# A change to a kernel

A Trainium2 kernel in raw Bass for eight cores. Each change is traced through the code before it is run; then its result is given, and at the end why.

## The inputs

From the reference program:

~~~python
kernel_name = 'mk_adaln_attn_ffn_d1_seqx_r8_202c52'
~~~

The reference program's inputs, by name, type and shape, before any split over the cores:

~~~text
x: float32 [32, 32, 256]
cond_2048: float32 [32, 256]
L0_cond_W_emb: float32 [256, 512]
L0_cond_b_emb: float32 [512]
L0_cond_g_norm: float32 [256]
L0_cond_W_qkv: float32 [256, 768]
L0_cond_g_q: float32 [16]
L0_cond_g_k: float32 [16]
L0_cond_W_out: float32 [256, 256]
L0_attn_w_qkv: float32 [768, 256]
L0_attn_b_qkv: float32 [768]
L0_attn_w_out: float32 [256, 256]
L0_attn_b_out: float32 [256]
L0_cond2_ada_w: float32 [256, 1536]
L0_cond2_ada_b: float32 [1536]
L0_cond2_qkv_w: float32 [256, 6144]
L0_cond2_qkv_b: float32 [6144]
L0_cond2_out_w: float32 [2048, 256]
L0_cond2_out_b: float32 [256]
L0_cond2_ffn_w1: float32 [256, 1024]
L0_cond2_ffn_b1: float32 [1024]
L0_cond2_ffn_w2: float32 [1024, 256]
L0_cond2_ffn_b2: float32 [256]
L0_ffn_w_gate_up: float32 [1408, 256]
L0_ffn_w_down: float32 [256, 704]
L0_ffn_norm_weight: float32 [256]
~~~

## The kernel

This version passes the check below. Parts that the changes do not touch are left out, as marked.

~~~python
from contextlib import ExitStack
import numpy as np
import concourse.bass as bass
from concourse import mybir
F32 = mybir.dt.float32
BF16 = mybir.dt.bfloat16
ALU = mybir.AluOpType
ACT = mybir.ActivationFunctionType
AX = mybir.AxisListType
CORES = 8
P = 128
NB, T, D = 32, 32, 256
B = NB // CORES
N = B * T
KD = D // P
H = 16
HD = D // H
QUAD = 32
NQ = P // QUAD
DH = 128
HG = 4
NG = H // HG
FF = 1024
KF = FF // P
F = 704
FH = F // 2
KB = (F + P - 1) // P
ROUND = 12582912.0
NEG = -1e30
LEAST = 1e-5
WARM_SET, EPS_SET, ONES_SET, ROUND_SET = 1, 3, 4, 5
VW = HD + 1
PACK1 = {"xT": KD * N, "cond": KD * B, "b_emb": 2 * KD, "g_norm": KD, "gq": 1, "gk": 1, "even": 1, "odd": 1,
         "b_qk2": 2 * KD, "b_out": KD}
ROWS = {"ada_b": 6 * D, "out_b": D, "ffn_b2": D, "norm_w": D}
PACK3 = {"qkv_b": 3 * H, "ffn_b1": KF}
ADA = 512
NA = 6 * D // ADA
def columns(pack):
    at, first = {}, 0
    for name, n in pack.items():
        at[name] = (first, first + n)
        first += n
    return at, first
AT1, N1 = columns(PACK1)
ATR, NR = columns(ROWS)
AT3, N3 = columns(PACK3)
SHAPES = {
# ... lines 49 to 53 left out
def build(nc, a, out):
    with ExitStack() as ctx:
        def sb(name, shape, dt=F32):
            return ctx.enter_context(nc.sbuf_tensor(name, shape, dt))
        sems = {}
        def sem(name):
            if name not in sems:
                sems[name] = ctx.enter_context(nc.semaphore(name))
            return sems[name]
        pack1, pack3 = sb("pack1", [P, N1]), sb("pack3", [P, N3])
        rows, b_v2 = sb("rows", [P, NR]), sb("b_v2", [1, D])
        def part(tile, at, name, k=None):
            t = tile[:, at[name][0]:at[name][1]]
            return t if k is None else t.rearrange("p (k n) -> p k n", k=k)
        xT, cond = part(pack1, AT1, "xT", KD), part(pack1, AT1, "cond", KD)
        b_emb, g_norm, gq, gk = (part(pack1, AT1, n) for n in ("b_emb", "g_norm", "gq", "gk"))
# ... lines 70 to 98 left out
        on, oT, o2T = sb("on", [P, D]), sb("oT", [P, KD, N]), sb("o2T", [P, KD, N])
# ... lines 100 to 124 left out
        qkv2_room = w_qkv2[:, :, :, :].rearrange("p c k n -> p (c k n)")
        rg, hid = qkv2_room[:, 0:F], qkv2_room[:, F:2 * F + 1]
        quant_used = KD * 2 * F + KB * D
        hq = quant_room[:, quant_used:quant_used + KB * P]
        hqT = quant_room[:, quant_used + KB * P:quant_used + 2 * KB * P].rearrange("p (k n) -> p k n", k=KB)
        ps = ctx.enter_context(nc.psum_tensor("ps", [P, 8, 512], F32))
        def bank(n, *shape, cols=512):
            t = ps[:, n, 0:cols]
            if len(shape) == 2:
                t = t.rearrange("p (a b) -> p a b", a=shape[0])
            if len(shape) == 3:
                t = t.rearrange("p (a b c) -> p a b c", a=shape[0], b=shape[1])
            return t
# ... lines 138 to 146 left out
        FOLD_BANKS = (2, 3)
# ... lines 148 to 153 left out
        def aT_by(g, h):
            return ps[:, 0 if g == NG - 1 and h >= HG // 2 else 7, h * N:(h + 1) * N]
        HF_BANKS = (0, 1, 2, 3, 6, 7)
        hf_ps, y4_ps = [bank(HF_BANKS[m % 6], cols=N) for m in range(KF)], [bank(4, cols=P), bank(5, cols=P)]
        xqT_ps = bank(5, cols=KD * N // 2).bitcast(BF16)
        gu_ps = [bank(c, cols=FH) for c in range(4)]
        HB = KB // 2
        hqT_ps = [bank(b, cols=HB * N // 2).bitcast(BF16).rearrange("p (k n) -> p k n", k=HB) for b in (6, 4)]
        down_ps = [bank(7, cols=P), bank(5, cols=P)]
        COLS = [slice(c * P, (c + 1) * P) for c in range(D // P)]
        def by_seq(t):
            return t.rearrange("p k (b t) -> p k b t", t=T)
        def heads(t, d=HD):
            return t.rearrange("p (h d) -> p h d", d=d)
# ... lines 168 to 196 left out
        def loaded(engine, name):
            engine.wait_ge(sem(name), 16)
        block = ctx.enter_context(nc.Block())
        @block.sync
        def _(sp):
            for name, dst, src in loads:
                sp.dma_start(dst, src).then_inc(sem(name), 16)
            sp.wait_ge(sem("result"), 1)
            sp.dma_start(out[:, COLS[0]], res[:, COLS[0]]).then_inc(sem("stored"), 16)
            sp.wait_ge(sem("stored"), 2 * 16)
        @block.gpsimd
        def _(pool):
            G = nc.gpsimd
# ... lines 210 to 256 left out
            for k in range(KD):
                G.tensor_scalar(xT[:, k, :], xT[:, k, :], b_out[:, k:k + 1], None, ALU.add).then_inc(sem("x_biased"), 1)
            loaded(pool, "in_rows")
            pool.wait_ge(sem("shift1_raw"), 1)
            G.tensor_tensor(shift1, shift1, ada_b[:, 0:D], ALU.add).then_inc(sem("mod_kept_shift1"), 1)
            G.tensor_scalar(nw[:, :], norm_w, 1.0, None, ALU.mult).then_inc(sem("nw_kept"), 1)
            pool.wait_ge(sem("mod_kept1"), 1)
            G.tensor_tensor(xg[:, :], gate1, out_b, ALU.mult).then_inc(sem("gate1_b"), 1)
# ... lines 265 to 275 left out
        def _(pe):
            mm, tr = nc.tensor.matmul, nc.tensor.transpose
            def accumulate(dst, pairs):
                for k, (w, m) in enumerate(pairs):
                    last = mm(dst, w, m, start=(k == 0), stop=(k == len(pairs) - 1))
                return last
            def keep_warm(n, b):
                for _ in range(n):
                    mm(ps[:, b, :], warm[:, :], warm[:, :].unsqueeze(1).broadcast_to([P, 4, P]), start=True, stop=True)
# ... lines 285 to 290 left out
            pe.wait_ge(sem("cond_spread"), 1)
            for c, name in enumerate(("in_w_scale", "in_w_shift")):
                loaded(pe, name)
                for m in range(KD):
# ... lines 295 to 315 left out
            def sum_queries():
                pe.wait_ge(sem("q_squared"), 1)
                for m in range(KD):
                    last = mm(qsum_ps[:, :, m, :], qsq[:, m, :], blk[:, 0:P:HD].rearrange("p (g r) -> p g r", r=2), start=True, stop=True)
                last.then_inc(sem("qsum_made"), 1)
            def ada(c, first, end):
                loaded(pe, f"in_ada{c}")
                for q in range(first, end, 2 if (end - first) % 2 == 0 else 1):
                    n = 2 * P if (end - first) % 2 == 0 else P
                    cols = slice(q * P, q * P + n)
                    dst = gate2_ps if c == 2 and q >= 2 else ada_ps[c][:, cols]
                    last = accumulate(dst, [(cond_rep[:, k, :], ada_w[:, c, k, cols]) for k in range(KD)])
                return last
            def fold(rr):
                accumulate(bank(FOLD_BANKS[rr], cols=D), [(w1_fold[:, k, rr * P:(rr + 1) * P], w_qkv2[:, K1, k, :]) for k in range(KD)]
                           ).then_inc(sem("fold_made"), 1)
            def scores(l):
                for half in range(2):
                    for b in range(B):
                        for k in range(KD):
                            for g in range(half * NQ // 2, (half + 1) * NQ // 2):
                                pair, seq = slice(g * QUAD, (g + 1) * QUAD), slice(b * T, (b + 1) * T)
                                last = mm(sc_ps[seq, g, k * 2 * T:(k + 1) * 2 * T], qT[pair, k, seq],
                                          kT2[pair, k, b, :, :].rearrange("p r t -> p (r t)"),
                                          start=(l == 1), stop=(l == 1 or k == KD - 1))
                    last.then_inc(sem(f"scores{l}"), 1)
                    if l == 1 and half == 0:
                        sum_queries()
            def head_out(l):
                pe.wait_ge(sem(f"vblk_made{l}"), B)
                pe.wait_ge(sem("vblk_set"), 2 * B)
                for n, t in enumerate((0, 2, 1, 3)):
                    if n % 2 == 0:
                        pe.wait_ge(sem(f"pT_made{l}"), n // 2 + 1)
                    for r in range(NQ):
                        h = NQ * t + r
                        k, g, e = h // 8, (h % 8) // 2, h % 2
                        last = mm(o_by[r * QUAD:(r + 1) * QUAD, t // 2 * B:(t // 2 + 1) * B, t % 2, :], pT[:, g * 4 + k * 2 + e, :],
                              vblk[l - 1][:, h, :, :], start=True, stop=True)
                last.then_inc(sem(f"o_made{l}"), 1)
# ... lines 356 to 404 left out
            def feature_major(n):
                for k in range(KD):
                    pe.wait_ge(sem(f"xmod_made{n}"), k + 1)
                    tr(xmT_ps[n][k], xmod[:, k * P:(k + 1) * P], ident[:, :]).then_inc(sem(f"xmT_made{n}"), 1)
            def project(g, c, dst, made):
                for h in range(HG):
                    last = accumulate(dst[:, h * N:(h + 1) * N],
                                      [(w_qkv[g][:, k, c, h * DH:(h + 1) * DH], xmT[:, k, :]) for k in range(KD)])
                last.then_inc(sem(made), 1)
# ... lines 414 to 430 left out
            def project_v(g):
                if g:
                    pe.wait_ge(sem("vh_kept"), g)
                else:
                    pe.wait_ge(sem("x1_kept"), 1)
                if g == 2:
                    pe.wait_ge(sem("wmean_made"), 1)
                accumulate(vh_ps, [(xmT[:, k, :], w_qkv[g][:, k, 2, :]) for k in range(KD)]).then_inc(sem("vh_made"), 1)
            def head_scores(g):
                pe.wait_ge(sem("kh_kept"), g + 1)
                pe.wait_ge(sem("qh_kept"), g + 1)
                if g:
                    pe.wait_ge(sem("hshifted"), g)
                for h in range(HG):
                    for b in range(B):
                        seq = slice(b * T, (b + 1) * T)
                        last = mm(hsc_ps[seq, h * T:(h + 1) * T], qh[g % 2][:, h, seq], kh[g % 2][:, h, seq],
                                  start=True, stop=True)
                last.then_inc(sem("hscores"), 1)
            def attend(g):
                pe.wait_ge(sem("vh_kept"), g + 1)
                pe.wait_ge(sem("hpT_made"), g + 1)
                if g:
                    pe.wait_ge(sem("aT_kept"), g)
                for h in range(HG):
                    last = mm(aT_by(g, h), vh[g % 2][:, h * DH:(h + 1) * DH], hpT[:, h, :], start=True, stop=True)
                    if g == NG - 1 and h == HG // 2 - 1:
                        last.then_inc(sem("aT_made"), 1)
                last.then_inc(sem("aT_made"), 1)
            def project_out(g):
                loaded(pe, f"in_w_out{2 * g // NG}")
                pe.wait_ge(sem("aT_kept"), g + 1)
                if g < NG - 1:
                    for h in range(HG):
                        n = g * HG + h
                        last = mm(y3_ps, aT[g % 2][:, h, :], w_out[:, n, :], start=(n == 0), stop=(n == H - HG - 1))
                    if g == NG - 2:
                        last.then_inc(sem("y3_made"), 1)
                    return
                for c in range(2):
                    for h in range(HG):
                        if c == 0 and h == HG // 2:
                            pe.wait_ge(sem("aT_kept"), g + 2)
                        last = mm(y3_last[c], aT[g % 2][:, h, :], w_out[:, g * HG + h, COLS[c]], start=(h == 0), stop=(h == HG - 1))
                    last.then_inc(sem("y3_last_made"), 1)
            ada(1, 2, 4).then_inc(sem("mod_made1"), 1)
            ada(2, 0, 1)
            def sizes_spread(j):
                pe.wait_ge(sem("wsum_made"), (2, 3)[j])
                if j == 0:
                    pe.wait_ge(sem("vh_kept"), 2)
                else:
                    pe.wait_ge(sem("qh_kept"), NG)
                cols = (slice(0, 2), slice(2, 3))[j]
                mm(wsum_ps[j], ones[:, :], wsum[:, cols], start=True, stop=True).then_inc(sem("wsum_spread"), 1)
            feature_major(1)
            ada(2, 1, 2).then_inc(sem("mod_made_scale2"), 1)
            project_qk(0)
            project_v(0)
            head_scores(0)
            for g in range(1, NG):
                if g == 2:
                    sizes_spread(0)
                project_qk(g)
                attend(g - 1)
                if g < NG - 1:
                    project_v(g)
                    head_scores(g)
                else:
                    head_scores(g)
                    project_v(g)
                project_out(g - 1)
            attend(NG - 1)
            project_out(NG - 1)
            ada(2, 2, 4).then_inc(sem("mod_made_gate2"), 1)
            sizes_spread(1)
            keep_warm(6, 7)
            feature_major(2)
            loaded(pe, "in_w_ff1")
            def forward(m, k):
                return mm(hf_ps[m], w_ff1[:, k, m * P:(m + 1) * P], xmT[:, k, :], start=(k == 0), stop=(k == KD - 1))
            pe.wait_ge(sem("xmT_kept2_0"), 1)
            forward(0, 0)
            forward(1, 0)
            pe.wait_ge(sem("xmT_kept2_1"), 1)
            for m in range(KF):
                if HF_BANKS[m % 6] == 3:
                    pe.wait_ge(sem("wmean_made"), 2)
                if HF_BANKS[m % 6] == 6:
                    pe.wait_ge(sem("mod_kept_gate2"), 1)
                if m >= len(HF_BANKS):
                    pe.wait_ge(sem("hT_kept"), m - len(HF_BANKS) + 1)
                if m >= 2:
                    forward(m, 0)
                forward(m, 1).then_inc(sem("hf_made"), 1)
            loaded(pe, "in_w_ff2")
            for c in range(2):
                for m in range(KF):
                    pe.wait_ge(sem("hT_kept"), m + 1)
                    last = mm(y4_ps[c], hT[:, m, :], w_ff2[:, m, COLS[c]], start=(m == 0), stop=(m == KF - 1))
                last.then_inc(sem("y4_made"), 1)
            keep_warm(9, 7)
            pe.wait_ge(sem("xq_made"), 1)
            for k in range(KD):
                last = tr(xqT_ps[:, k * N:(k + 1) * N], xq[:, k * P:(k + 1) * P], identb[:, :])
            last.then_inc(sem("xqT_made"), 1)
            pe.wait_ge(sem("wq_made"), 3)
            pe.wait_ge(sem("xqT_kept"), 1)
            for c in (0, 2, 1, 3):
                accumulate(gu_ps[c], [(xqT[:, k, :], wguq[:, k, c * FH:(c + 1) * FH]) for k in range(KD)]
                           ).then_inc(sem("gu_made"), 1)
            keep_warm(12, 7)
            pe.wait_ge(sem("zeros_set"), 2)
            for j in range(2):
                pe.wait_ge(sem("hq_made"), j + 1)
                for k in range(HB):
                    last = tr(hqT_ps[j][:, k, :], hq[:, (j * HB + k) * P:(j * HB + k + 1) * P], identb[:, :])
                last.then_inc(sem("hqT_made"), 1)
            for j in range(2):
                pe.wait_ge(sem("hqT_kept"), j + 1)
                for c in range(2):
                    for k in range(j * HB, (j + 1) * HB):
                        last = mm(down_ps[c], hqT[:, k, :], wdnq[:, k, COLS[c]], start=(k == 0), stop=(k == KB - 1))
                    if j == 1:
                        last.then_inc(sem("down_made"), 1)
        @block.scalar
        def _(act):
            f = nc.scalar.activation
            nc.scalar.preload_act_table_set("natural_log_exp_and_others")
            logs = []
            def inverse_root(dst, src, n, eps, made):
                logs.append(made)
                f(dst, src, ACT.Ln, bias=eps[:, :], scale=1.0 / n).then_inc(sem("logs_made"), 1)
                act.wait_ge(sem("logs_made"), len(logs))
                f(dst, dst, ACT.Exp, scale=-0.5).then_inc(sem(made), 1)
            act.wait_ge(sem("consts_set"), EPS_SET)
            loaded(act, "in_pack1")
            f(xsq[:, :, :], xT, ACT.Square).then_inc(sem("xsq_made"), 1)
            def fill_values(l, first, end):
                act.wait_ge(sem(f"v_made{l}"), 1)
                act.wait_ge(sem("vblk_zeroed"), 2)
                for b in range(first, end):
                    seq = slice(b * T, (b + 1) * T)
                    f(vblk[l - 1][seq, :, b, 0:HD], heads(v_ps[l - 1][seq, :]), ACT.Copy).then_inc(sem(f"vblk_made{l}"), 1)
            act.wait_ge(sem("ss_made"), 1)
            inverse_root(rstd0[:, :], ss_ps, D, eps6, "rstd0_made")
            for m in range(KD):
                act.wait_ge(sem("kT_made1"), m + 1)
                f(ksq[:, m, :], kT_ps[:, m, :], ACT.Square).then_inc(sem("k_squared"), 1)
            act.wait_ge(sem("ksum_made"), 2)
            inverse_root(kr[:, :, :], ksum_ps, HD, eps6, "kr_made")
            act.wait_ge(sem("qT_made1"), 1)
            f(qT[:, :, :], qT_ps, ACT.Copy).then_inc(sem("qT_kept1"), 1)
            act.wait_ge(sem("qT_kept1"), 1)
            f(qsq[:, :, :], qT[:, :, :], ACT.Square).then_inc(sem("q_squared"), 1)
            fill_values(1, 0, 2)
            act.wait_ge(sem("qsum_made"), 1)
            inverse_root(qr[:, :], qsum_ps.rearrange("p g k r -> p (g k r)"), HD, eps6, "qr_made")
            fill_values(1, 2, B)
            def exponentials(l, j, scale):
                if l == 1:
                    act.wait_ge(sem(f"scaled1_{j}"), 1)
                else:
                    act.wait_ge(sem("shifted2"), j + 1)
                half = slice(j * H // 2, (j + 1) * H // 2)
                f(pr[:, half, :], sc[:, half, :], ACT.Exp, scale=scale).then_inc(sem(f"exp{l}"), 1)
            def keep_fold(rr):
                act.wait_ge(sem("fold_made"), rr + 1)
                f(w_fold[:, rr, :], bank(FOLD_BANKS[rr], cols=D), ACT.Copy).then_inc(sem("fold_kept"), 1)
            for j in range(2):
                exponentials(1, j, 1.0)
            for rr in range(KD):
                keep_fold(rr)
            act.wait_ge(sem("shift1_made"), 1)
            f(shift1, ada_ps[0][:, 0:D], ACT.Copy).then_inc(sem("shift1_raw"), 1)
            act.wait_ge(sem("o2T_made"), 1)
            f(o2T[:, :, :], o2T_ps, ACT.Copy).then_inc(sem("o2T_kept"), 1)
            for k in range(KD):
                act.wait_ge(sem("q2T_made"), k + 1)
                last = f(qT[:, k, :], q2T_ps[k], ACT.Identity, bias=b_qk2[:, k:k + 1])
            last.then_inc(sem("qT_kept2"), 1)
            for j in range(2):
                exponentials(2, j, HD ** -0.5)
                fill_values(2, j, 2 * j + 1)
            def weight_size(j, w):
                f(sizes_room[j], w, ACT.Abs, accum_out=wsum[:, j:j + 1]).then_inc(sem("wsum_made"), 1)
            act.wait_ge(sem("mv1"), 1)
            inverse_root(rstd[:, 0:1], mv[:, 1:2], 1, eps6, "rstd1_made")
            act.wait_ge(sem("xm_made1"), 1)
            act.wait_ge(sem("xmT_made1"), 1)
            f(xmT[:, 0, :], xmT_ps[1][0], ACT.Copy).then_inc(sem("xmT_kept1_0"), 1)
            f(x1[:, :].rearrange("p (c n) -> p c n", c=2), y2_all, ACT.Copy).then_inc(sem("x1_kept"), 1)
            def keep_k(g):
                loaded(act, "in_pack3")
                if g >= 2:
                    act.wait_ge(sem("hscores"), g - 1)
                act.wait_ge(sem("kh_made"), g + 1)
                for h in range(HG):
                    n = H + g * HG + h
                    last = f(kh[g % 2][:, h, :], kh_ps[g % 2][:, h * N:(h + 1) * N], ACT.Identity, bias=qkv_b[:, n:n + 1])
                last.then_inc(sem("kh_kept"), 1)
            def keep_v(g):
                act.wait_ge(sem("vh_made"), g + 1)
                if g >= 2:
                    act.wait_ge(sem("aT_made"), g - 1)
                f(vh[g % 2][:, :], vh_ps, ACT.Copy).then_inc(sem("vh_kept"), 1)
            def head_exp(g):
                act.wait_ge(sem("hshifted"), g + 1)
                if g:
                    act.wait_ge(sem("hpT_made"), g)
                f(hpr[:, :, :], hsc[:, :, :], ACT.Exp, scale=DH ** -0.5).then_inc(sem("hexp"), 1)
            for g in range(NG):
                keep_k(g)
                if g == 1:
                    loaded(act, "in_wgu")
                    for k in range(KD):
                        weight_size(k, wgu[:, k, :])
                if g == 2:
                    loaded(act, "in_wdn")
                    weight_size(KD, wdn[:, :, :])
                if g < NG - 1:
                    keep_v(g)
                    head_exp(g)
                else:
                    head_exp(g)
                    keep_v(g)
            act.wait_ge(sem("mv2"), 1)
            inverse_root(rstd[:, 1:2], mv[:, 1:2], 1, eps6, "rstd2_made")
            nc.scalar.preload_act_table_set("gelu_and_others")
            for m in range(KF):
                act.wait_ge(sem("hf_made"), m + 1)
                f(hT[:, m, :], hf_ps[m], ACT.Gelu, bias=ffn_b1[:, m:m + 1]).then_inc(sem("hT_kept"), 1)
            nc.scalar.preload_act_table_set("sqrt_and_others")
            act.wait_ge(sem("xc_made"), 1)
            f(squares[:, COLS[0]], xc[:, COLS[0]], ACT.Square, accum_out=q8[:, 8:9]).then_inc(sem("ss3_made"), 1)
            act.wait_ge(sem("xc_made"), 2)
            f(squares[:, COLS[1]], xc[:, COLS[1]], ACT.Square, accum_out=q8[:, 0:1]).then_inc(sem("ss3_made"), 1)
            act.wait_ge(sem("ss3_made"), 2)
            act.wait_ge(sem("ss3_eps"), 1)
            f(q8[:, 0:1], q8[:, 0:1], ACT.Sqrt, bias=q8[:, 9:10], scale=LEAST ** 2 / D).then_inc(sem("std3_made"), 1)
            for j in range(2):
                act.wait_ge(sem("gu_made"), 2 * j + 1)
                f(rg[:, j * FH:(j + 1) * FH], gu_ps[j], ACT.Relu).then_inc(sem("relu_made"), 1)
            act.wait_ge(sem("relu_made"), 2)
            f(rg[:, FH:F], rg[:, FH:F], ACT.Square).then_inc(sem("relu_squared"), 1)
            act.wait_ge(sem("consts_set"), ROUND_SET)
            act.wait_ge(sem("hinv_made"), 1)
            f(hid[:, HB * P:F], hid[:, HB * P:F], ACT.Identity, bias=round_to[:, :], scale=q8[:, 3:4]).then_inc(sem("h_scaled1"), 1)
            act.wait_ge(sem("result"), 2)
            act.dma_start(out[:, COLS[1]], res[:, COLS[1]]).then_inc(sem("stored"), 16)
        @block.vector
        def _(dve):
            V = nc.vector
            at = {}
            def mark(name, step):
                at[name] = at["steps"] = at.get("steps", 0) + 1
            loaded(dve, "in_pack1")
            mark("gqk_made", V.tensor_tensor(kscale[:, 2:3], gq, gk, ALU.mult).then_inc(sem("vector_steps"), 1))
            V.tensor_scalar(bk2[:, 0, :], b_qk2[:, KD:2 * KD], even, None, ALU.mult)
            mark("bk2_made", V.tensor_scalar(bk2[:, 1, :], b_qk2[:, KD:2 * KD], odd, None, ALU.mult).then_inc(sem("vector_steps"), 1))
            dve.wait_ge(sem("vector_steps"), at["gqk_made"])
            V.tensor_scalar(kscale[:, 0:1], kscale[:, 2:3], even, HD ** -0.5, ALU.mult, ALU.mult)
            V.tensor_scalar(kscale[:, 1:2], kscale[:, 2:3], odd, HD ** -0.5, ALU.mult, ALU.mult).then_inc(sem("kscale_made"), 1)
            mark("b_scale_made", V.tensor_scalar(b_scale[:, :], b_emb[:, 0:KD], 1.0, None, ALU.add).then_inc(sem("vector_steps"), 1))
            dve.wait_ge(sem("rstd0_made"), 1)
            for k in range(KD):
                mark(f"xn_rms{k}", V.scalar_tensor_tensor(xn[:, k, :], xT[:, k, :], g_norm[:, k:k + 1], rstd0[:, :], ALU.mult, ALU.mult
                                                          ).then_inc(sem("vector_steps"), 1))
            dve.wait_ge(sem("mod1_made"), 1)
            for k in range(KD):
                dve.wait_ge(sem("vector_steps"), at[f"xn_rms{k}"])
                mark(f"xn_scaled{k}", V.scalar_tensor_tensor(xn[:, k, :], mod_ps[0][:, k, :], b_scale[:, k:k + 1], xn[:, k, :], ALU.add, ALU.mult
                                                             ).then_inc(sem("vector_steps"), 1))
            dve.wait_ge(sem("mod1_made"), 2)
            for k in range(KD):
                dve.wait_ge(sem("vector_steps"), at[f"xn_scaled{k}"])
                V.scalar_tensor_tensor(xn[:, k, :], mod_ps[1][:, k, :], b_emb[:, KD + k:KD + k + 1], xn[:, k, :], ALU.add, ALU.add
                                       ).then_inc(sem("xn_made"), 1)
            dve.wait_ge(sem("kscale_made"), 1)
            dve.wait_ge(sem("kr_made"), 1)
            for e in range(2):
                V.scalar_tensor_tensor(kT2[:, :, :, e, :], kT_ps.rearrange("p k (b t) -> p k b t", t=T), kscale[:, e:e + 1],
                                       by_seq(kr[:, :, :]), ALU.mult, ALU.mult).then_inc(sem("kT_kept1"), 1)
            def softmax(l):
                s = sc_ps.rearrange("p g (h t) -> p g h t", t=T)
                HALF = NQ // 2
                if l == 2:
                    dve.wait_ge(sem("exp1"), 2)
                for j in range(2):
                    hs = slice(j * H // 2, (j + 1) * H // 2)
                    dve.wait_ge(sem(f"scores{l}"), j + 1)
                    mark(f"max{l}", V.tensor_reduce(hmax[:, hs], s[:, j * HALF:(j + 1) * HALF], AX.X, ALU.max).then_inc(sem("vector_steps"), 1))
                    dve.wait_ge(sem("vector_steps"), at[f"max{l}"])
                    V.tensor_tensor(sc[:, hs, :].rearrange("p (g h) t -> p g h t", g=HALF), s[:, j * HALF:(j + 1) * HALF],
                                    hmax[:, hs].rearrange("p (g h) -> p g h", g=HALF).unsqueeze(3).broadcast_to([P, HALF, H // NQ, T]),
                                    ALU.subtract).then_inc(sem(f"shifted{l}"), 1)
                    if l == 1 and j == 1:
                        dve.wait_ge(sem("shifted1"), 2)
                        dve.wait_ge(sem("qr_made"), 1)
                        V.tensor_tensor(sc[:, hs, :], sc[:, hs, :], qr[:, hs].unsqueeze(2).broadcast_to([P, H // 2, T]), ALU.mult
                                        ).then_inc(sem("scaled1_1"), 1)
                for j in range(2):
                    hs = slice(j * H // 2, (j + 1) * H // 2)
                    dve.wait_ge(sem(f"exp{l}"), j + 1)
                    V.transpose(pT[:, hs, :].rearrange("p h t -> p (h t)"), pr[:, hs, :].rearrange("p h t -> p (h t)")
                                ).then_inc(sem(f"pT_made{l}"), 1)
                    if l == 2 and j == 0:
                        dve.wait_ge(sem("v_made2"), 1)
                        seq = slice((B - 1) * T, B * T)
                        V.tensor_copy(vblk[1][seq, :, B - 1, 0:HD], heads(v_ps[1][seq, :])).then_inc(sem("vblk_made2"), 1)
            def normalise(l):
                dve.wait_ge(sem(f"o_made{l}"), 1)
                mark(f"rinv_made{l}", V.reciprocal(rinv[:, :].rearrange("p (m s) -> p m s", s=2), o_by[:, :, :, HD]).then_inc(sem("vector_steps"), 1))
                dve.wait_ge(sem("vector_steps"), at[f"rinv_made{l}"])
                V.tensor_tensor(on[:, :].rearrange("p (m s d) -> p m s d", s=2, d=HD), o_by[:, :, :, 0:HD],
                                rinv[:, :].rearrange("p (m s) -> p m s", s=2).unsqueeze(3).broadcast_to([P, KD * B, 2, HD]), ALU.mult
                                ).then_inc(sem("on_made"), 1)
                dve.wait_ge(sem("on_made"), l)
                V.transpose(oT[:, :, :].rearrange("p k n -> p (k n)"), on[:, :]).then_inc(sem(f"oT_kept{l}"), 1)
            def keep_mod(cols, src, name):
                loaded(dve, "in_rows")
                dve.wait_ge(sem(f"mod_made{name}"), 1)
                V.tensor_tensor(mod[:, cols], src, ada_b[:, cols], ALU.add).then_inc(sem(f"mod_kept{name}"), 1)
            def keep_scale(scale, cols, src, made, name):
                loaded(dve, "in_rows")
                dve.wait_ge(sem(made), 1)
                mark(name, V.scalar_tensor_tensor(scale, src, 1.0, ada_b[:, cols], ALU.add, ALU.add).then_inc(sem("vector_steps"), 1))
            softmax(1)
            normalise(1)
            dve.wait_ge(sem("vector_steps"), at["bk2_made"])
# ... lines 761 to 769 left out
            def layer_norm(n, src, scale, shift):
                dve.wait_ge(sem("vector_steps"), at[f"stats{n}"])
                V.bn_aggr(mv[:, :], stats[:, :]).then_inc(sem(f"mv{n}"), 1)
                dve.wait_ge(sem(f"mv{n}"), 1)
                V.scalar_tensor_tensor(xm[:, :].rearrange("p (c n) -> p c n", c=2), src, mv[:, 0:1], scale.rearrange("p (c n) -> p c n", c=2),
                                       ALU.subtract, ALU.mult).then_inc(sem(f"xm_made{n}"), 1)
                dve.wait_ge(sem(f"xm_made{n}"), 1)
                dve.wait_ge(sem(f"rstd{n}_made"), 1)
                for cols in COLS:
                    V.scalar_tensor_tensor(xmod[:, cols], xm[:, cols], rstd[:, n - 1:n], shift[:, cols], ALU.mult, ALU.add
                                           ).then_inc(sem(f"xmod_made{n}"), 1)
            def keep_xmT(n, k):
                dve.wait_ge(sem(f"xmT_made{n}"), k + 1)
                V.tensor_copy(xmT[:, k, :], xmT_ps[n][k]).then_inc(sem(f"xmT_kept{n}_{k}"), 1)
# ... lines 784 to 786 left out
            dve.wait_ge(sem("vector_steps"), at["scale1_made"])
# ... lines 788 to 792 left out
            def keep_q(g):
                loaded(dve, "in_pack3")
                dve.wait_ge(sem("qh_made"), g + 1)
                if g >= 2:
                    dve.wait_ge(sem("hscores"), g - 1)
                V.tensor_tensor(qh[g % 2][:, :, :], qh_ps[g % 2].rearrange("p (h n) -> p h n", n=N),
                                qkv_b[:, g * HG:(g + 1) * HG].unsqueeze(2).broadcast_to([P, HG, N]), ALU.add
                                ).then_inc(sem("qh_kept"), 1)
            def soft_heads(g):
                s = hsc_ps.rearrange("p (h t) -> p h t", t=T)
                def by_head(t):
                    return t[:, :].unsqueeze(2).broadcast_to([P, HG, T])
                dve.wait_ge(sem("hscores"), g + 1)
                mark("hmax", V.tensor_reduce(hm[:, :], s, AX.X, ALU.max).then_inc(sem("vector_steps"), 1))
                dve.wait_ge(sem("vector_steps"), at["hmax"])
                if g:
# ... lines 809 to 812 left out
                dve.wait_ge(sem("vector_steps"), at["hsum"])
                mark("hinv", V.reciprocal(hi[:, :], hi[:, :]).then_inc(sem("vector_steps"), 1))
                dve.wait_ge(sem("vector_steps"), at["hinv"])
                mark("hprob", V.tensor_tensor(hpr[:, :, :], hpr[:, :, :], by_head(hi), ALU.mult).then_inc(sem("vector_steps"), 1))
                dve.wait_ge(sem("vector_steps"), at["hprob"])
# ... lines 818 to 825 left out
            def keep_a(g):
                parts = 2 if g == NG - 1 else 1
                n = HG // parts
                for j in range(parts):
                    dve.wait_ge(sem("aT_made"), g + 1 + j)
                    hs, first = slice(j * n, (j + 1) * n), 2 * H + g * HG + j * n
                    V.tensor_tensor(aT[g % 2][:, hs, :], ps[:, 0 if j else 7, j * n * N:(j + 1) * n * N].rearrange("p (h n) -> p h n", n=N),
                                    qkv_b[:, first:first + n].unsqueeze(2).broadcast_to([P, n, N]), ALU.add
                                    ).then_inc(sem("aT_kept"), 1)
            def unit(j):
                dve.wait_ge(sem("wsum_spread"), j + 1)
                if j == 0:
                    mark("wgu_sum0", V.tensor_copy(wstat[:, 2:3], wsum_ps[0][:, 0:1]).then_inc(sem("vector_steps"), 1))
                    dve.wait_ge(sem("vector_steps"), at["wgu_sum0"])
                    mark("wgu_sum", V.tensor_tensor(wstat[:, 0:1], wsum_ps[0][:, 1:2], wstat[:, 2:3], ALU.add).then_inc(sem("vector_steps"), 1))
                    dve.wait_ge(sem("vector_steps"), at["wgu_sum"])
                    V.tensor_scalar(wstat[:, 0:1], wstat[:, 0:1], 1.0 / (2 * F * D), 1e-5, ALU.mult, ALU.max).then_inc(sem("wmean_made"), 1)
                else:
                    V.tensor_scalar(wstat[:, 1:2], wsum_ps[1], 1.0 / (F * D), 1e-5, ALU.mult, ALU.max).then_inc(sem("wmean_made"), 1)
                dve.wait_ge(sem("wmean_made"), j + 1)
                mark("wscale_made", V.reciprocal(wstat[:, 2 + j:3 + j], wstat[:, j:j + 1]).then_inc(sem("vector_steps"), 1))
                mark("wstep_made", V.tensor_scalar(wstat[:, 4 + j:5 + j], wstat[:, j:j + 1], (LEAST, 1.0)[j] / 127.0, None, ALU.mult).then_inc(sem("vector_steps"), 1))
                dve.wait_ge(sem("vector_steps"), at["wscale_made"])
            PIECES = [(wgu[:, 0, :], wguq[:, 0, :], 0), (wgu[:, 1, :], wguq[:, 1, :], 0), (wdn[:, :, :], wdnq, 1)]
            def quantise(piece, step):
                w, wq, j = PIECES[piece]
                if step == 0:
                    mark(f"w_rounded{piece}", V.tensor_scalar(w, w, wstat[:, 2 + j:3 + j], ROUND, ALU.mult, ALU.add
                                                              ).then_inc(sem("vector_steps"), 1))
                if step == 1:
                    dve.wait_ge(sem("vector_steps"), at[f"w_rounded{piece}"])
                    mark(f"w_capped{piece}", V.tensor_scalar(wq, w, ROUND, 1.0, ALU.subtract, ALU.min
                                                             ).then_inc(sem("vector_steps"), 1))
                if step == 2:
                    dve.wait_ge(sem("vector_steps"), at[f"w_capped{piece}"])
                    V.tensor_scalar(wq, wq, -1.0, None, ALU.max).then_inc(sem("wq_made"), 1)
            keep_q(0)
            soft_heads(0)
            for g in range(1, NG):
                if g == 2:
                    unit(0)
                    quantise(0, 0)
                if g == 3:
                    for step in range(3):
                        quantise(1, step)
                keep_q(g)
                keep_a(g - 1)
                if g == 2:
                    quantise(0, 1)
                    quantise(0, 2)
                soft_heads(g)
            dve.wait_ge(sem("y3_made"), 1)
            dve.wait_ge(sem("mod_kept1"), 1)
            dve.wait_ge(sem("vector_steps"), at["scale2_made"])
            mark("y3_gated", V.tensor_tensor(y_gated[:, :], y3_ps, gate1, ALU.mult).then_inc(sem("vector_steps"), 1))
            keep_a(NG - 1)
            dve.wait_ge(sem("vector_steps"), at["y3_gated"])
            dve.wait_ge(sem("xg_biased"), 1)
            mark("xg_most", V.tensor_tensor(xg[:, :], xg[:, :], y_gated[:, :], ALU.add).then_inc(sem("vector_steps"), 1))
            def gated(y_ps, made, gate, dst, name):
                for c in range(2):
                    dve.wait_ge(sem(made), c + 1)
                    mark(f"{name}_gated{c}", V.tensor_tensor(y_gated[:, COLS[c]], y_ps[c], gate[:, COLS[c]], ALU.mult).then_inc(sem("vector_steps"), 1))
                    dve.wait_ge(sem("vector_steps"), at[f"{name}_gated{c}"])
                    V.tensor_tensor(dst[:, COLS[c]], dst[:, COLS[c]], y_gated[:, COLS[c]], ALU.add).then_inc(sem(f"{name}_made"), 1)
                    yield c
            dve.wait_ge(sem("vector_steps"), at["xg_most"])
            for c in gated(y3_last, "y3_last_made", gate1, xg, "xg"):
                dve.wait_ge(sem("xg_made"), c + 1)
                mark("stats2", V.bn_stats(stats[:, 6 * c:6 * c + 6], xg[:, COLS[c]]).then_inc(sem("vector_steps"), 1))
            layer_norm(2, xg[:, :].rearrange("p (c n) -> p c n", c=2), scale2, shift2)
            for k in range(KD):
                keep_xmT(2, k)
            keep_mod(slice(2 * ADA + D, 3 * ADA), gate2_ps, "_gate2")
            unit(1)
            for step in range(3):
                quantise(2, step)
            dve.wait_ge(sem("mod_kept_gate2"), 1)
            S_STD, S_ZMAX, S_MAX, S_INV, S_RSTD, S_STEP, S_CUBE, S_LEAST, S_HALF, S_EPS = range(10)
            col = [q8[:, j:j + 1] for j in range(10)]
            dve.wait_ge(sem("xc_biased"), 1)
            dve.wait_ge(sem("nw_kept"), 1)
            for c in gated(y4_ps, "y4_made", gate2, xc, "xc"):
                dve.wait_ge(sem("xc_made"), c + 1)
                mark("z_made", V.tensor_tensor(z[:, COLS[c]], xc[:, COLS[c]], nw[:, COLS[c]], ALU.mult).then_inc(sem("vector_steps"), 1))
                dve.wait_ge(sem("vector_steps"), at["z_made"])
                mark("zmax_made", V.tensor_reduce(hmax2[:, c:c + 1], z[:, COLS[c]], AX.X, ALU.max, apply_absolute_value=True).then_inc(sem("vector_steps"), 1))
                if c == 0:
                    dve.wait_ge(sem("ss3_made"), 1)
                    V.tensor_scalar(col[S_EPS], col[S_HALF], LEAST ** 2 / D, 1e-5 * LEAST ** 2, ALU.mult, ALU.add).then_inc(sem("ss3_eps"), 1)
            dve.wait_ge(sem("vector_steps"), at["zmax_made"])
            dve.wait_ge(sem("std3_made"), 1)
            mark("xmax_made", V.tensor_scalar(col[S_MAX], hmax2[:, 0:1], hmax2[:, 1:2], col[S_STD], ALU.max, ALU.max).then_inc(sem("vector_steps"), 1))
            dve.wait_ge(sem("vector_steps"), at["xmax_made"])
            mark("xinv_made", V.reciprocal(col[S_INV], col[S_MAX]).then_inc(sem("vector_steps"), 1))
            dve.wait_ge(sem("vector_steps"), at["xinv_made"])
            mark("x_scaled", V.tensor_scalar(z[:, :], z[:, :], col[S_INV], 127.0, ALU.mult, ALU.mult).then_inc(sem("vector_steps"), 1))
            dve.wait_ge(sem("vector_steps"), at["x_scaled"])
            V.tensor_scalar(xq[:, :], z[:, :], ROUND, ROUND, ALU.add, ALU.subtract).then_inc(sem("xq_made"), 1)
            mark("rstd_made", V.reciprocal(col[S_RSTD], col[S_STD]).then_inc(sem("vector_steps"), 1))
            dve.wait_ge(sem("vector_steps"), at["rstd_made"])
            dve.wait_ge(sem("vector_steps"), at["wstep_made"])
            mark("xstep_made", V.tensor_scalar(col[S_STEP], col[S_MAX], col[S_RSTD], wstat[:, 4:5], ALU.mult, ALU.mult).then_inc(sem("vector_steps"), 1))
            dve.wait_ge(sem("xqT_made"), 1)
            V.tensor_scalar(xqT[:, :, :].rearrange("p k n -> p (k n)"), xqT_ps, -128.0, 127.0, ALU.max, ALU.min).then_inc(sem("xqT_kept"), 1)
            dve.wait_ge(sem("vector_steps"), at["xstep_made"])
            mark("xstep3_made", V.tensor_scalar(col[S_CUBE], col[S_STEP], col[S_STEP], col[S_STEP], ALU.mult, ALU.mult).then_inc(sem("vector_steps"), 1))
            dve.wait_ge(sem("vector_steps"), at["xstep3_made"])
            mark("cube_inv", V.reciprocal(col[S_LEAST], col[S_CUBE]).then_inc(sem("vector_steps"), 1))
            dve.wait_ge(sem("vector_steps"), at["cube_inv"])
            mark("least_made", V.tensor_scalar(hid[:, F:F + 1], col[S_LEAST], 1e-5, None, ALU.mult).then_inc(sem("vector_steps"), 1))
            first, second = slice(0, FH), slice(FH, F)
            dve.wait_ge(sem("gu_made"), 2)
            dve.wait_ge(sem("relu_made"), 1)
            mark("up_gated", V.tensor_tensor(hid[:, first], gu_ps[2], rg[:, first], ALU.mult).then_inc(sem("vector_steps"), 1))
            dve.wait_ge(sem("vector_steps"), at["up_gated"])
            mark("hid_made0", V.tensor_tensor(hid[:, first], hid[:, first], rg[:, first], ALU.mult).then_inc(sem("vector_steps"), 1))
            dve.wait_ge(sem("gu_made"), 4)
            dve.wait_ge(sem("relu_squared"), 1)
            mark("hid_made1", V.tensor_tensor(hid[:, second], gu_ps[3], rg[:, second], ALU.mult).then_inc(sem("vector_steps"), 1))
            dve.wait_ge(sem("vector_steps"), at["hid_made0"])
            dve.wait_ge(sem("vector_steps"), at["hid_made1"])
            dve.wait_ge(sem("vector_steps"), at["least_made"])
            mark("hmax_made", V.tensor_reduce(hmax2[:, 0:1], hid[:, 0:F + 1], AX.X, ALU.max, apply_absolute_value=True).then_inc(sem("vector_steps"), 1))
            dve.wait_ge(sem("vector_steps"), at["hmax_made"])
            mark("hpart_made", V.tensor_scalar(col[S_MAX], hmax2[:, 0:1], 1.0 / 127.0, None, ALU.mult).then_inc(sem("vector_steps"), 1))
            dve.wait_ge(sem("vector_steps"), at["hpart_made"])
            V.reciprocal(col[S_INV], col[S_MAX]).then_inc(sem("hinv_made"), 1)
            dve.wait_ge(sem("hinv_made"), 1)
            HALVES = ((0, HB * P, 0, HB), (HB * P, F, HB, KB))
            for j, (first, end, _, _) in enumerate(HALVES):
                if j == 0:
                    mark("h_scaled0", V.tensor_scalar(hid[:, first:end], hid[:, first:end], col[S_INV], ROUND, ALU.mult, ALU.add
                                                      ).then_inc(sem("vector_steps"), 1))
                    dve.wait_ge(sem("vector_steps"), at["h_scaled0"])
                else:
                    dve.wait_ge(sem("h_scaled1"), 1)
                V.tensor_scalar(hq[:, first:end], hid[:, first:end], ROUND, None, ALU.subtract).then_inc(sem("hq_made"), 1)
            for j, (_, _, first, end) in enumerate(HALVES):
                dve.wait_ge(sem("hqT_made"), j + 1)
                V.tensor_scalar(hqT[:, first:end, :], hqT_ps[j], -128.0, 127.0, ALU.max, ALU.min).then_inc(sem("hqT_kept"), 1)
            mark("hstep_made", V.tensor_scalar(col[S_STEP], col[S_MAX], col[S_CUBE], wstat[:, 1:2], ALU.mult, ALU.mult).then_inc(sem("vector_steps"), 1))
            dve.wait_ge(sem("vector_steps"), at["hstep_made"])
            for c in range(2):
                dve.wait_ge(sem("down_made"), c + 1)
                V.scalar_tensor_tensor(res[:, COLS[c]], down_ps[c], col[S_STEP], x1[:, COLS[c]], ALU.mult, ALU.add).then_inc(sem("result"), 1)
def layout(inputs):
    i = {n: np.asarray(v) for n, v in inputs.items()}
    def rows_first(w):
        return w.reshape(-1, P, w.shape[-1]).transpose(1, 0, 2)
    def column(v):
        return v.reshape(-1, P).T
    def small_heads(w):
        return w.reshape(KD, 2, NQ, HD, -1).transpose(2, 1, 3, 0, 4).reshape(P, KD, -1)
    order = small_heads(np.arange(D)[:, None])[:, :, 0].T.reshape(-1)
    w1 = i["L0_cond_W_out"][order][:, order]
    w_qkv1 = i["L0_cond_W_qkv"].reshape(KD, P, 3, D).transpose(1, 0, 2, 3)
    parity = (np.arange(P) // HD % 2).astype(np.float32)
    w2 = i["L0_attn_w_qkv"].T
    w_qkv2 = small_heads(w2).reshape(P, KD, 3, D)
    b2 = i["L0_attn_b_qkv"]
    w_down = np.concatenate([i["L0_ffn_w_down"].T, np.zeros((KB * P - F, D), np.float32)])
    shared = {
        "rows": np.tile(np.concatenate([i["L0_cond2_ada_b"], i["L0_cond2_out_b"], i["L0_cond2_ffn_b2"],
                                        i["L0_ffn_norm_weight"]]), (P, 1)),
        "b_v2": b2[None, 2 * D:],
        "w_emb": i["L0_cond_W_emb"].reshape(KD, P, 2, D).transpose(2, 1, 0, 3),
        "w_k1": w_qkv1[:, :, 1], "w_qv1": w_qkv1[:, :, 0::2].transpose(2, 0, 1, 3),
        "w1_fold": rows_first(w1.T), "w1_apply": rows_first(w1), "w_k2": w_qkv2[:, :, 1], "w_qv2": w_qkv2[:, :, 0::2].transpose(0, 2, 1, 3),
        "w_out2": small_heads(i["L0_attn_w_out"].T), "ada_w": i["L0_cond2_ada_w"].reshape(KD, P, NA, ADA).transpose(2, 1, 0, 3),
        "w_gate_up": rows_first(i["L0_ffn_w_gate_up"].T), "w_down": rows_first(w_down),
        "w_qkv": i["L0_cond2_qkv_w"].reshape(KD, P, 3, NG, HG * DH).transpose(3, 1, 0, 2, 4),
        "w_out": i["L0_cond2_out_w"].reshape(2, H // 2, P, D).transpose(0, 2, 1, 3), "w_ff1": rows_first(i["L0_cond2_ffn_w1"]),
        "w_ff2": rows_first(i["L0_cond2_ffn_w2"]),
        "pack3": np.concatenate([column(i["L0_cond2_qkv_b"]), column(i["L0_cond2_ffn_b1"])], 1),
    }
    maps = []
    for c in range(CORES):
        x = i["x"][c * B:(c + 1) * B].reshape(N, D)
        cond = i["cond_2048"][c * B:(c + 1) * B]
        own = {
            "pack1": np.concatenate([
                rows_first(x.T).reshape(P, -1), rows_first(cond.T).reshape(P, -1), column(i["L0_cond_b_emb"]),
                column(i["L0_cond_g_norm"]), np.tile(i["L0_cond_g_q"], P // HD)[:, None],
                np.tile(i["L0_cond_g_k"], P // HD)[:, None], (1 - parity)[:, None], parity[:, None],
                column(b2[:2 * D]), column(i["L0_attn_b_out"])], 1),
        }
        maps.append({n: np.ascontiguousarray(v) for n, v in {**shared, **own}.items()})
        shared = {n: maps[0][n] for n in shared}
    return maps
def kernel(**inputs):
    import concourse.bacc as bacc
    from concourse.bass_utils import run_bass_kernel_spmd
    nc = bacc.Bacc("TRN2", target_bir_lowering=False, num_devices=1)
    aps = {n: nc.dram_tensor(f"in_{n}", s, F32, kind="ExternalInput").ap() for n, s in SHAPES.items()}
    out = nc.dram_tensor("out", (N, D), F32, kind="ExternalOutput").ap()
    build(nc, aps, out)
    maps = [{f"in_{n}": v for n, v in m.items()} for m in layout(inputs)]
    r = run_bass_kernel_spmd(nc, maps, core_ids=list(range(CORES)))
    return np.concatenate([r.results[c]["out"].reshape(B, T, D) for c in range(CORES)])
~~~

## The check

Each version is built for the chip and then run in the instruction-level simulator with its race detector on. The run must end, and the outputs must be finite and agree with the reference within bounds. A version can fail by a data race, a semaphore race, a deadlock, NaN or inf, wrong values, a read of memory that it has not written, or a refusal by the build. The simulator fills memory that was never written with NaN and refuses most reads of bytes that still belong to an earlier tile.

## Change 1, to the kernel above

~~~diff
--- before.py
+++ after.py
@@ -536,7 +536,7 @@
             last.then_inc(sem("xqT_made"), 1)
             pe.wait_ge(sem("wq_made"), 3)
             pe.wait_ge(sem("xqT_kept"), 1)
-            for c in (0, 2, 1, 3):
+            for c in range(4):
                 accumulate(gu_ps[c], [(xqT[:, k, :], wguq[:, k, c * FH:(c + 1) * FH]) for k in range(KD)]
                            ).then_inc(sem("gu_made"), 1)
             keep_warm(12, 7)
@@ -668,10 +668,11 @@
             act.wait_ge(sem("ss3_made"), 2)
             act.wait_ge(sem("ss3_eps"), 1)
             f(q8[:, 0:1], q8[:, 0:1], ACT.Sqrt, bias=q8[:, 9:10], scale=LEAST ** 2 / D).then_inc(sem("std3_made"), 1)
-            for j in range(2):
-                act.wait_ge(sem("gu_made"), 2 * j + 1)
-                f(rg[:, j * FH:(j + 1) * FH], gu_ps[j], ACT.Relu).then_inc(sem("relu_made"), 1)
-            act.wait_ge(sem("relu_made"), 2)
+            act.wait_ge(sem("gu_made"), 1)
+            f(rg[:, 0:FH], gu_ps[0], ACT.Relu).then_inc(sem("relu_made"), 1)
+            act.wait_ge(sem("relu_made"), 1)
+            f(rg[:, 0:FH], rg[:, 0:FH], ACT.Square).then_inc(sem("relu_squared"), 1)
+            act.wait_ge(sem("second_relu"), 1)
             f(rg[:, FH:F], rg[:, FH:F], ACT.Square).then_inc(sem("relu_squared"), 1)
             act.wait_ge(sem("consts_set"), ROUND_SET)
             act.wait_ge(sem("hinv_made"), 1)
@@ -936,13 +937,11 @@
             mark("least_made", V.tensor_scalar(hid[:, F:F + 1], col[S_LEAST], 1e-5, None, ALU.mult).then_inc(sem("vector_steps"), 1))
             first, second = slice(0, FH), slice(FH, F)
             dve.wait_ge(sem("gu_made"), 2)
-            dve.wait_ge(sem("relu_made"), 1)
-            mark("up_gated", V.tensor_tensor(hid[:, first], gu_ps[2], rg[:, first], ALU.mult).then_inc(sem("vector_steps"), 1))
-            dve.wait_ge(sem("vector_steps"), at["up_gated"])
-            mark("hid_made0", V.tensor_tensor(hid[:, first], hid[:, first], rg[:, first], ALU.mult).then_inc(sem("vector_steps"), 1))
-            dve.wait_ge(sem("gu_made"), 4)
-            dve.wait_ge(sem("relu_squared"), 1)
-            mark("hid_made1", V.tensor_tensor(hid[:, second], gu_ps[3], rg[:, second], ALU.mult).then_inc(sem("vector_steps"), 1))
+            V.tensor_scalar(rg[:, second], gu_ps[1], 0.0, None, ALU.max).then_inc(sem("second_relu"), 1)
+            for j, half in enumerate((first, second)):
+                dve.wait_ge(sem("gu_made"), 3 + j)
+                dve.wait_ge(sem("relu_squared"), 1 + j)
+                mark(f"hid_made{j}", V.tensor_tensor(hid[:, half], gu_ps[2 + j], rg[:, half], ALU.mult).then_inc(sem("vector_steps"), 1))
             dve.wait_ge(sem("vector_steps"), at["hid_made0"])
             dve.wait_ge(sem("vector_steps"), at["hid_made1"])
             dve.wait_ge(sem("vector_steps"), at["least_made"])
~~~

### Trace

1. The hunks in order.
 - PE: the loop order over `gu_ps[c]` changes from (0, 2, 1, 3) to 0, 1, 2, 3. It touches PSUM banks 0 to 3, `xqT`, `wguq` and `gu_made`.
 - ACT: the two-trip Relu loop becomes Relu of bank 0 into `rg[:, 0:FH]`, then Square of that half in place, a wait on the new `second_relu`, and Square of `rg[:, FH:F]`. It touches `relu_made` (now one increment) and `relu_squared` (now two).
 - DVE: `tensor_scalar` max writes `rg[:, second]` from bank 1, and a two-trip loop writes `hid` from banks 2 and 3. The step `up_gated` goes; `relu_made` is no longer awaited on DVE.

2. What does each `gu_made` value now mean? FH = 704/2 = 352, so c = 0 covers weight columns 0:352, c = 1 covers 352:704, c = 2 covers 704:1056 and c = 3 covers 1056:1408. The first two are gate halves, the last two up halves. Each group has KD = 2 matmuls and the last increments. Values 1, 2, 3, 4 now stand for banks 0, 1, 2, 3. The Trainium skill's TensorE page says matmuls start and complete in program order, so a value v means the first v groups are done. Readers: ACT waits 1 and reads `gu_ps[0]`; DVE waits 2 and reads `gu_ps[1]`; trip j = 0 waits 3 and reads `gu_ps[2]`; trip j = 1 waits 4 and reads `gu_ps[3]`. All four pairs match. No other printed line waits on `gu_made`.

3. Can two engines meet in one PSUM bank? While ACT reads bank 0, PE may write banks 1, 2 and 3. DVE reads bank 1 after value 2, with PE then in banks 2, 3 or, in `keep_warm(12, 7)`, bank 7. ACT on bank 0 and DVE on bank 1 can overlap, on different banks. After that PE writes `hqT_ps` in banks 6 and 4 and `down_ps` in banks 7 and 5, none of them a gu bank. One group is 352 fp32 columns, 1408 bytes of the 2048 in a bank.

4. Are banks 0 to 3 free before the reordered writes? `HF_BANKS[m % 6]` puts m = 0, 1, 2, 3, 6, 7 in banks 0, 1, 2, 3, 0, 1. The y4 loop on PE waits `hT_kept` up to 8, after ACT's last Gelu read, and it precedes the gu loop on PE. Swapping banks 1 and 2 therefore changes nothing about who still reads them.

5. Does ACT's first half read what is written? Relu of bank 0 writes `rg[:, 0:352]` and brings `relu_made` to 1; `act.wait_ge(sem("relu_made"), 1)` stands before the in-place Square, so the same-engine read-after-write has its semaphore. The old wait of 2 would now starve, but it is replaced by 1 and no printed line asks for 2.

6. Does the second half cross engines with order? DVE writes `rg[:, 352:704]` and increments `second_relu`; ACT waits `second_relu` 1, squares those bytes in place and brings `relu_squared` to 2; DVE waits 2 before it reads `rg[:, second]`. The first half is likewise read only after `relu_squared` 1. A complete chain both ways, with no element of `rg` written by two unordered instructions.

7. Could the wait `relu_squared >= 1` be met by the wrong Square? Both increments come from ACT, first half first. The Trainium skill's PSUM page states that the ScalarE queue is strict FIFO, and the second Square also sits behind the first in that queue. `hT_kept` is counted in the same manner by eight Gelu steps from ACT. The value 1 belongs to the first Square.

8. `rg` lives in `qkv2_room`, the bytes of `w_qkv2`. DVE is now a writer of columns 352:704, formerly ACT's. Could a read of the old weights be pending? The printed reader is PE's `fold`, many instructions earlier on PE, and `gu_made` 2 follows it in completion order. The lines that hold the other uses of `w_qkv2` are left out; the new write stands behind the same PE completions as the ACT write of those columns did, and one bank earlier in count only. `hid` occupies F:2F+1, columns 704:1409, disjoint from `rg`.

9. Does the removal of `up_gated` break the step numbers? `mark` adds one to `at["steps"]` as the instruction is traced, and each marked instruction increments `vector_steps` once. With `up_gated` both vanish together. The max instruction increments `second_relu` and is not marked. `at["hid_made0"]` and `at["hid_made1"]` are both set by the f-string before their waits, and `least_made` keeps its own mark. `half`, `j`, `first` and `second` are all defined before use; the later rebinding of `first` comes after the loop.

10. Is the removed `relu_made` wait on DVE missed? Its purpose was `rg[:, first]`; `relu_squared` 1 comes after that Relu and the Square. ACT's removed wait for bank 1 is moot, as ACT no longer reads bank 1. The old read of `hid[:, first]` by a second multiply is gone, with the wait that guarded it.

11. Is there a cycle? DVE reaches `second_relu` after `xqT_made` and `gu_made` 2, neither held up by the new ACT lines. PE needs `xqT_kept` and `wq_made` before the gu loop, both earlier on DVE, and nothing from ACT inside the loop. ACT waits `second_relu`, which DVE issues before asking for any `relu_squared`. ACT then waits `hinv_made`, which DVE gives after both halves and the max; DVE asks for `h_scaled1` only after that.

12. Are the operands legal? `V.tensor_scalar(rg[:, second], gu_ps[1], 0.0, None, ALU.max)` has one PSUM input, an immediate and an SBUF output, on an engine that reads PSUM. Each `tensor_tensor` has one PSUM and one SBUF input. Relu and Square are as before, so the table set loaded for Sqrt has no new function to hold. One more semaphore name is added; the total cannot be formed from the printed lines, and growth is one.

13. Are the values the same? The old first half was (up · r) · r; now it is up · r². The second half was already up · r². Sums are integers of size at most 256 · 128 = 32768, so r² is at most about 1.1e9 and the product about 3.5e13, finite in fp32. Rounding may differ in the last bit, which could tip a quantised element on a rare tie, a small effect. Max with 0.0 equals Relu for finite input.

14. Weighing: no fault was found on the printed lines. The riskiest new access is the DVE write of `rg[:, second]` followed by ACT's in-place Square, closed by `act.wait_ge(sem("second_relu"), 1)` and `dve.wait_ge(sem("relu_squared"), 1 + j)`. The forecast is that the version passes, with a little doubt left for the unseen uses of `w_qkv2`.

Verdict before the run: it passes the check (chance of passing: 94 in 100).

### Result

The version passed the check. It also gave the right result on a Trainium2 chip.

## Why change 1 passed

A near version failed with a semaphore race:

~~~text
SemaphoreRace: Activation (I-896) waits for semaphore $246 relu_made >= 1, which can be met by Activation (I-894) (incremented it to 1) and also by DVE (I-1202) (incremented it to 2): on hardware the wait may pass after either.
~~~

From that version to this one:

~~~diff
--- before.py
+++ after.py
@@ -673,5 +673,5 @@
             act.wait_ge(sem("relu_made"), 1)
             f(rg[:, 0:FH], rg[:, 0:FH], ACT.Square).then_inc(sem("relu_squared"), 1)
-            act.wait_ge(sem("relu_made"), 2)
+            act.wait_ge(sem("second_relu"), 1)
             f(rg[:, FH:F], rg[:, FH:F], ACT.Square).then_inc(sem("relu_squared"), 1)
             act.wait_ge(sem("consts_set"), ROUND_SET)
@@ -938,5 +938,5 @@
             first, second = slice(0, FH), slice(FH, F)
             dve.wait_ge(sem("gu_made"), 2)
-            V.tensor_scalar(rg[:, second], gu_ps[1], 0.0, None, ALU.max).then_inc(sem("relu_made"), 1)
+            V.tensor_scalar(rg[:, second], gu_ps[1], 0.0, None, ALU.max).then_inc(sem("second_relu"), 1)
             for j, half in enumerate((first, second)):
                 dve.wait_ge(sem("gu_made"), 3 + j)
~~~

The easiest place to break was the hand-over of `rg`, whose halves now come from two engines. ACT writes `rg[:, 0:FH]` and squares it in place behind `act.wait_ge(sem("relu_made"), 1)`. DVE writes `rg[:, second]`, and ACT squares that half behind `act.wait_ge(sem("second_relu"), 1)`.

The near version let DVE increment `relu_made` as well, with ACT waiting for 2. The message names the flaw: the wait `relu_made >= 1` can be met by Activation I-894 and also by DVE I-1202. DVE waits only for `gu_made` 2 before its max, and nothing makes it follow ACT's Relu. If DVE increments first, the value 1 says nothing about ACT's own half, and the Square may read `rg[:, 0:FH]` before the Relu has finished.

With `.then_inc(sem("second_relu"), 1)` on the DVE instruction, each of the two waits has exactly one increment that can meet it. What the message objects to is a wait that may pass after either of two increments.

The shared counter `relu_squared` stays sound: both increments are ACT's, and the second Square stands behind the first in a queue that the Trainium skill's PSUM page calls strict FIFO. The reordered matmuls agree with the waits: `gu_made` 1 to 4 now mean banks 0 to 3.

The trace in hindsight. Steps 5 and 6 decided it: the first half waits on ACT's own `relu_made`, the second on DVE's `second_relu`. Step 7 put the two-source question to `relu_squared` alone. For `relu_made` the answer lies in step 5, "replaced by 1", and in step 9, where the max increments `second_relu`, but the trace never says that this separation matters.

Recounted: FH 352, 1408 bytes of 2048, `hid` in columns 704 to 1408, r² about 1.07e9 and the product about 3.5e13 all stand. 

Step 8 rested partly on left-out uses of `w_qkv2`; the run met no race there, which settles that doubt for the checker, and the chip gave the right result. Step 13's possible last-bit tie did not take the output out of bounds.

To carry over. When a change moves one of two counted steps to another engine, check every wait for less than the full total: if either of two unordered engines can meet it, give each engine its own semaphore. A wait for the full total may share one, as PE's wait for `B` on `vblk_made2` does, with three increments from ACT and one from DVE.
